# A change to a kernel

A Trainium2 kernel in raw Bass. Each change is traced through the code before it is run; then its result is given, and at the end why.

## The inputs

From the reference program:

~~~python
kernel_name = 'mk_conv_preact_d4_conv_nhwc128_r2_d8515e'
~~~

The reference program's inputs, by name, type and shape:

~~~text
x: float32 [1, 256, 256, 64]
L0_conv_Wa1: float32 [64, 16]
L0_conv_ba1: float32 [16]
L0_conv_Wa2: float32 [64, 16]
L0_conv_ba2: float32 [16]
L0_conv_Wb1: float32 [64, 16]
L0_conv_bb1: float32 [16]
L0_conv_Wb2: float32 [64, 16]
L0_conv_bb2: float32 [16]
L0_conv_ln2_g: float32 [16]
L0_conv_ln2_b: float32 [16]
L0_conv_Wg: float32 [64, 64]
L0_conv_bg: float32 [64]
L0_conv_Wz: float32 [16, 64]
L0_conv_bz: float32 [64]
L1_conv_mask: float32 [1, 256, 256]
L1_conv_pi_w: float32 [64, 64]
L1_conv_gi_w: float32 [64, 64]
L1_conv_pi_b: float32 [64]
L1_conv_gi_b: float32 [64]
L1_conv_po_w: float32 [64, 32]
L1_conv_go_w: float32 [64, 32]
L1_conv_po_b: float32 [64]
L1_conv_go_b: float32 [64]
L1_conv_ni_w: float32 [64]
L1_conv_ni_b: float32 [64]
L1_conv_no_w: float32 [32]
L1_conv_no_b: float32 [32]
L2_conv_norm_in_w: float32 [64]
L2_conv_norm_in_b: float32 [64]
L2_conv_g_in_w: float32 [128, 64]
L2_conv_p_in_w: float32 [128, 64]
L2_conv_g_out_w: float32 [64, 64]
L2_conv_norm_out_w: float32 [64]
L2_conv_norm_out_b: float32 [64]
L2_conv_p_out_w: float32 [64, 64]
L3_conv_src_mask: float32 [1, 256]
L3_conv_norm_scale: float32 [64]
L3_conv_norm_bias: float32 [64]
L3_conv_W_left: float32 [64, 64]
L3_conv_b_left: float32 [64]
L3_conv_W_right: float32 [64, 64]
L3_conv_b_right: float32 [64]
L3_conv_W_lgate: float32 [64, 64]
L3_conv_b_lgate: float32 [64]
L3_conv_W_rgate: float32 [64, 64]
L3_conv_b_rgate: float32 [64]
L3_conv_W_ogate: float32 [64, 64]
L3_conv_b_ogate: float32 [64]
L3_conv_out_norm_scale: float32 [64]
L3_conv_out_norm_bias: float32 [64]
L3_conv_W_out: float32 [64, 64]
L3_conv_b_out: float32 [64]
~~~

## The kernel

This version passes the check below. Parts that the changes do not touch are left out, as marked.

~~~python
from contextlib import ExitStack
import numpy as np
import concourse.bass as bass
from concourse import mybir
F32 = mybir.dt.float32
BF16 = mybir.dt.bfloat16
ALU = mybir.AluOpType
ACT = mybir.ActivationFunctionType
ds = bass.ds
P = 128
N = 256
C = 64
HALF = N * N // 2
T = 512
# ... lines 15 to 18 left out
SB = 5
# ... lines 20 to 28 left out
def constants():
# ... lines 30 to 32 left out
    for at, n in ((K_C64, 64), (K_C32, 32), (K_C16, 16)):
# ... lines 34 to 39 left out
    for t in range(NT):
        if SQUARED_ON_VECTOR(t // 2):
            first = 64 * (t % 2) + 32 * (t % 4 // 2) + 6 * (t // 4 % SB)
            k[first:first + 6, K_UNSHIFT + t // 4 // SB] = 1
# ... lines 44 to 92 left out
class Core:
    def __init__(self, nc, ctx, ins, out):
# ... lines 95 to 104 left out
        self.cols = sb("cols", [P, 9])
# ... lines 106 to 109 left out
        self.fold = sb("fold", [P, 24])
# ... lines 111 to 114 left out
        self.shift = self.fold[:, 12:13]
# ... lines 116 to 125 left out
    def two_banks(self, first):
        return self.banks[:, first:first + 2, :].rearrange("p n x -> p (n x)")
    def products_of(self, nq, n):
        return self.products[nq][:, nq * n:nq * n + nq].rearrange("w v h c x -> (v h c) w x")
    def spread_factors(self, pe, nq, out, parts, k, start=True, stop=True):
# ... lines 131 to 135 left out
        for q in range(nq):
            for h in range(2):
                row = 4 * (nq * (k // 2) + q) + 2 * h + k % 2
                one = self.sel[r, SEL_ROW + row:SEL_ROW + row + 1].broadcast_to([parts.shape[0], n])
                first = 64 * q + n * h
                mm = pe.matmul(out[first:first + n, :], one, parts, start=start, stop=stop)
        return mm
    def area(self, shape, at, dt=F32):
# ... lines 144 to 154 left out
    def sems(self, phase, names):
        if not self.spent or self.spent[-1][0] != phase:
            if len(self.spent) >= 2:
                for s in self.spent[-2][1]:
                    self.nc.gpsimd.sem_clear(s)
            if len(self.spent) >= 3:
                for s in self.spent[-3][1]:
                    self.nc.release_semaphore(s)
            self.spent.append((phase, []))
        found = [self.nc.alloc_semaphore(f"{phase}_{n}") for n in names.split()]
        self.spent[-1][1].extend(found)
        return found
# ... lines 167 to 182 left out
        for name, raw, at in (("g2", "g_in_w", 0), ("p2", "p_in_w", 0), ("go2", "g_out_w", h * C),
                              ("pout", "p_out_w", h * C)):
            put(name, h * C, at, ins[f"L2_conv_{raw}"].T)
        for name, raw, at in (("g3", "lgate", 0), ("g3", "rgate", C), ("p3", "left", 0), ("p3", "right", C),
                              ("go3", "ogate", h * C), ("wout", "out", h * C)):
# ... lines 188 to 195 left out
    layer = {**dict.fromkeys(VECTORS[1:5], "L0"), **dict.fromkeys(VECTORS[5:13], "L1"),
             **dict.fromkeys(VECTORS[13:17], "L2"), **dict.fromkeys(VECTORS[17:], "L3")}
# ... lines 198 to 202 left out
def begin(core):
# ... lines 204 to 208 left out
    xin, at = core.area([BUFS, 2 * KC * C], 0)
    xpix, at = core.area([PAIRED, T], at)
    consts, at = core.area([K_ALL], at)
    zc_t, at = core.area([P], at)
# ... lines 213 to 215 left out
    def columns(names, first=0, last=None):
        at = SLOT[names[0]]
        return core.w[:, at + first:at + (last or len(names)), :].rearrange("p n m -> p (n m)")
    cuts = [(n, a, min(a + 4, len(f[0]))) for n, f in enumerate(FOLDS) for a in range(0, len(f[0]), 4)]
    cut_bank = lambda n: bank[BANKS + n % 2][:, 0:(cuts[n][2] - cuts[n][1]) * P]
    with ExitStack() as ctx:
        (ident_in, weights_in, paired, turned, counted, kept, zc_made, bias_mm, zc_mm, scaled, bias_sb, placed, placed_p, centred,
         cut_kept) = core.sems("begin", "ident_in weights_in paired turned counted kept zc_made bias_mm zc_mm scaled bias_sb "
                               "placed placed_p centred cut_kept")
        landed = core.sems("begin", "in0 in1 in2")
# ... lines 226 to 234 left out
        def _(pe):
# ... lines 236 to 250 left out
            def cut(n):
                f, first, last = cuts[n]
# ... lines 253 to 259 left out
                pe.matmul(cut_bank(n), consts[:, centre:centre + P], columns(names, first, last), start=True,
# ... lines 261 to 292 left out
        def _(act):
# ... lines 294 to 296 left out
            def keep_cut(n):
                f, first, last = cuts[n]
                act.wait_ge(centred, n + 1)
                nc.scalar.copy(columns(FOLDS[f][0], first, last), cut_bank(n)).then_inc(cut_kept, 1)
# ... lines 301 to 307 left out
        def _(pool):
            def constants():
                pool.wait_ge(ident_in, 16)
                pool.wait_ge(weights_in, 48)
                for dst, at, n in ((core.ident, K_ID, P), (core.c64, K_C64, P), (core.grp, K_GRP, P),
                                   (core.summer, K_SUM, WIN), (core.cols, K_EPS5, 9),
# ... lines 314 to 324 left out
def fold_group_norm(core):
    nc, bank = core.nc, core.bank
    f = core.fold
    mean_var, gmean, dev, spread, gvar, r, b = (f[:, 0:2], f[:, 2:3], f[:, 3:4], f[:, 4:5], f[:, 5:6], f[:, 6:7], f[:, 7:8])
    b12, bg = f[:, 8:9], f[:, 9:10]
    w = lambda name: core.w[:, SLOT[name], :]
    with ExitStack() as ctx:
        dve_s, pe_s, pow_s = core.sems("fold0", "dve pe pow")
        block = ctx.enter_context(nc.Block())
        @block.vector
        def _(dve):
# ... lines 336 to 342 left out
            step.done(dve.scalar_tensor_tensor(out=spread, in0=dev, scalar=dev, in1=mean_var[:, 1:2],
                                               op0=ALU.mult, op1=ALU.add))
            dve.wait_ge(pe_s, 2)
            step.done(dve.tensor_scalar(gvar, bank[1][:, 0:1], 0.0, core.cols[:, 0:1], ALU.max, ALU.add))
# ... lines 347 to 354 left out
        def _(pool):
            pool.wait_ge(dve_s, 5)
            pool.tensor_tensor(r, gvar, core.cols[:, 2:3], ALU.pow).then_inc(pow_s, 1)
        @block.tensor
        def _(pe):
# ... lines 360 to 362 left out
            pe.matmul(bank[1][:, 0:1], core.grp[:, :], spread, start=True, stop=True).then_inc(pe_s, 1)
# ... lines 364 to 367 left out
def project0(core, b12):
    nc, bank, xT = core.nc, core.bank, core.xT
    DUOS, RING, OUT = NT // 4, 2, 3
    first, at = core.area([RING, 2 * T], 0)
    prod, at = core.area([RING, 2 * T], at)
    hid, at = core.area([OUT, 2, T], at)
    wst = core.w[:, SLOT["w12"], :]
    b_of = [core.fold[:, 13:14], core.fold[:, 15:16]]
    sides = (slice(0, 64), slice(64, 128))
    group = lambda w, k, h: slice(64 * k + 32 * (1 - h if w else h), 64 * k + 32 * (1 - h if w else h) + 32)
    with ExitStack() as ctx:
        biased, mm, one, two, act_s = core.sems("proj0", "biased mm one two act")
        stored = core.sems("proj0", "st0 st1 st2")
# ... lines 381 to 395 left out
        def _(act):
            def factor(n):
# ... lines 398 to 401 left out
                nc.scalar.activation(first[:, n % RING, :], core.two_banks(4 * (n % RING)), ACT.Identity,
# ... lines 403 to 414 left out
        def _(dve):
# ... lines 416 to 419 left out
            for n in range(DUOS):
# ... lines 421 to 423 left out
                dve.scalar_tensor_tensor(out=prod[:, n % RING, :], in0=core.two_banks(4 * (n % RING) + 2), scalar=b_of[1],
                                         in1=first[:, n % RING, :], op0=ALU.add, op1=ALU.mult).then_inc(two, 1)
# ... lines 426 to 436 left out
class GroupNorm:
    def __init__(self, core, layer, phase, names, sums_w):
        f = core.fold
        self.core, self.layer, self.names, self.sums_w = core, layer, names, sums_w
        self.mean_var, self.gmean, self.dev, self.spread, self.gvar, self.r = (f[:, 0:2], f[:, 2:3], f[:, 3:4], f[:, 4:5],
# ... lines 442 to 444 left out
        (self.steps, self.mean_in, self.gmean_in, self.spread_in, self.var_in, self.rooted, self.mm, self.weighed,
         self.shifts_in, self.scaled, self.shifted) = core.sems(
            phase, "steps mean_in gmean_in spread_in var_in rooted mm weighed shifts_in scaled shifted")
    def on_vector(self, dve):
        core, step = self.core, Steps(self.steps)
# ... lines 450 to 454 left out
        then(dve.tensor_reduce(core.total, core.tile_sums, axis=mybir.AxisListType.X, op=ALU.add))
# ... lines 456 to 458 left out
        if on_vector:
# ... lines 460 to 462 left out
            then(dve.scalar_tensor_tensor(out=self.spread, in0=self.dev, scalar=self.dev, in1=core.subset[:, 1:2],
                                          op0=ALU.mult, op1=ALU.add))
            then(dve.scalar_tensor_tensor(out=core.total[:, 1:2], in0=self.spread, scalar=float(n * T),
                                          in1=core.total[:, 1:2], op0=ALU.mult, op1=ALU.add))
        then(dve.tensor_tensor(self.dev, mean, core.shift, ALU.add))
        then(dve.scalar_tensor_tensor(out=self.spread, in0=self.dev, scalar=-1.0, in1=self.dev, op0=ALU.mult, op1=ALU.mult))
        then(dve.scalar_tensor_tensor(out=var, in0=core.total[:, 1:2], scalar=1.0 / HALF, in1=self.spread,
# ... lines 470 to 474 left out
        dve.scalar_tensor_tensor(out=self.spread, in0=self.dev, scalar=self.dev, in1=var, op0=ALU.mult,
                                 op1=ALU.add).then_inc(self.spread_in, 1)
        dve.wait_ge(self.mm, 2)
        dve.tensor_scalar(self.gvar, core.bank[1][:, 0:1], 0.0, core.cols[:, 0:1], ALU.max, ALU.add).then_inc(self.var_in, 1)
        dve.wait_ge(self.rooted, 1)
# ... lines 480 to 494 left out
        dve.tensor_scalar(self.unshift, core.cols[:, 5:9], self.mean_shifts[:, 1:2], None, ALU.mult).then_inc(self.shifted, 1)
    def on_pool(self, pool):
        pool.wait_ge(self.var_in, 1)
        pool.tensor_tensor(self.r, self.gvar, self.core.cols[:, 2:3], ALU.pow).then_inc(self.rooted, 1)
    def on_tensor(self, pe):
        core = self.core
# ... lines 501 to 503 left out
        pe.matmul(core.bank[1][:, 0:1], core.grp[:, :], self.spread, start=True, stop=True).then_inc(self.mm, 1)
        pe.wait_ge(self.shifts_in, 1)
        pe.matmul(core.bank[6][:, 0:2], core.c64[:, :], self.shifts, start=True, stop=True).then_inc(self.mm, 1)
def project(core, layer, gate_w, value_w, ogate_w):
# ... lines 508 to 519 left out
    h, at = core.area([H, T], 0)
    res, at = core.area([RP, NG, 2 * T], at)
    mean_sq, at = core.area([2, T], max(at, 2 * SLOTS * T))
    sd, at = core.area([2, T], at)
    rec, at = core.area([T], at)
    high, at = core.area([2, T], at, BF16)
    parts, at = core.area([SETS_OF_ROOTS, T], at, BF16)
    sums_w, at = core.area([2, WIN], at)
    later = [core.cols[:, 3 + n:4 + n] for n in range(2)]
    eps = core.cols[:, 1:2] if layer == 3 else core.cols[:, 0:1]
# ... lines 530 to 539 left out
        at = 64 * (q % 2) + 32 * (q // 2)
# ... lines 541 to 545 left out
    with ExitStack() as ctx:
        norm = GroupNorm(core, layer, f"proj{layer}", [n for n in (gate_w, value_w, ogate_w) if n], sums_w)
        (sq_a, sq_v, sum_mm, mean_sb, var_sb, sd_sb, rec_sb, split, fac_mm, h_sb, gate_mm, val_mm, gate_sb,
         val_sb) = core.sems(f"proj{layer}", "sq_a sq_v sum_mm mean_sb var_sb sd_sb rec_sb split fac_mm h_sb gate_mm "
                             "val_mm gate_sb val_sb")
        stored = core.sems(f"proj{layer}", "st0 st1 st2")
        block = ctx.enter_context(nc.Block())
        @block.tensor
        def _(pe):
            def two_tiles(outs, weights, movings, made):
                for out, x, first, second in ((outs[0], movings[0], lower, upper), (outs[1], movings[1], upper, lower)):
                    pe.matmul(out[first, :], weights[lower, lower], x[lower, :], start=True, stop=True)
# ... lines 558 to 579 left out
            def factors(t):
# ... lines 581 to 583 left out
                if t % (4 * SB) == 0:
                    pe.wait_ge(split, 4 * x + 4)
# ... lines 586 to 588 left out
                for n in range(2):
                    first = SEL_IN + 2 * (SB * (t % 4 // 2) + t // 4 % SB)
                    for h, side in enumerate(halves):
                        one = core.sel[halves[n], first + h:first + h + 1].broadcast_to([C, C])
# ... lines 593 to 644 left out
        def _(act):
# ... lines 646 to 658 left out
            def root(x):
                act.wait_ge(var_sb, 2 * x + 2)
                nc.scalar.activation(sd[:, x % 2, :], sd[:, x % 2, :], ACT.Sqrt, bias=eps).then_inc(sd_sb, 1)
# ... lines 662 to 664 left out
            def two_sigmoids(n, name, u, column, count):
                act.wait_ge(gate_mm, n + 2)
                first = (4, 0)[n % 4 // 2] if stacked else 4
                nc.scalar.activation(two_results(u, column), core.two_banks(first), ACT.Sigmoid,
# ... lines 669 to 671 left out
            nc.scalar.activation(core.fold[:, 14:15], core.cols[:, 0:1], ACT.Sqrt)
# ... lines 673 to 701 left out
        def _(pool):
            norm.on_pool(pool)
            for x in range(SETS_OF_ROOTS):
                rest = sd[:, x % 2, :]
                pool.wait_ge(rec_sb, x + 1)
                pool.tensor_scalar(high[:, 0, :], rec, later[0], None, ALU.mult).then_inc(split, 1)
                pool.wait_ge(split, 4 * x + 1)
                pool.tensor_tensor(rest, rec, high[:, 0, :], ALU.subtract).then_inc(split, 1)
                pool.wait_ge(split, 4 * x + 2)
                pool.tensor_scalar(high[:, 1, :], rest, later[1], None, ALU.mult).then_inc(split, 1)
                pool.wait_ge(split, 4 * x + 3)
                pool.tensor_tensor(parts[:, x, :], rest, high[:, 1, :], ALU.subtract).then_inc(split, 1)
        @block.vector
        def _(dve):
# ... lines 716 to 722 left out
            def variance(x):
                dve.wait_ge(mean_sb, x + 1)
                at_least(dve, split, 4 * (x - 1))
# ... lines 726 to 730 left out
            def inverse(x):
                dve.wait_ge(sd_sb, x + 1)
                at_least(dve, split, 4 * x)
# ... lines 734 to 770 left out
            dve.wait_ge(norm.steps, 1)
# ... lines 772 to 830 left out
def mix(core, layer, channels, offsets, turned, turns, cz, rows_out, mask, mask_t, sums):
    nc, bank = core.nc, core.bank
    s1, s2 = sums
    shift, msq = core.fold[:, 11:12], core.fold[:, 8:10]
    SINGLES, RING = 4, 4
# ... lines 836 to 840 left out
    zs, at = core.area([2 * OUT, X], (2 if mask is None else 4) * X)
    ab, at = core.area([4 * RING, X], at)
    sq, at = core.area([2, X], at)
    if turned:
        tt, at = core.area([4, X], at)
    if row_mask:
        columns_mask, at = core.area([N], at)
    mcol = core.fold[:, 12:14]
# ... lines 849 to 856 left out
    def source(o, c, n):
        first = offsets[c >= turned][o] + (c - turned if c >= turned else c)
        return image[:, :, :, first:first + n, :].rearrange("w v h m x -> (v h) w (m x)")
    with ExitStack() as ctx:
        (mask_in, mask_mm, mask_sb, masked_a, masked_b, turn_mm, ta_sb, tb_sb, z_mm, z_sb, sq_sb, s1_sb, s2_sb, begun,
         shifted) = core.sems(f"mix{layer}", "mask_in mask_mm mask_sb masked_a masked_b turn_mm ta_sb tb_sb z_mm z_sb "
                              "sq_sb s1_sb s2_sb begun shifted")
        single = core.sems(f"mix{layer}", " ".join(f"single{c}" for c in range(SINGLES)))
        landed = core.sems(f"mix{layer}", " ".join(f"in{n}" for n in range(RING)))
        stored = core.sems(f"mix{layer}", " ".join(f"st{n}" for n in range(OUT)))
        t_sb = (ta_sb, tb_sb)
        block = ctx.enter_context(nc.Block())
        def places(o, c, n):
            first = o * 2 * RING + c % (2 * RING)
            return ab[:, first:first + n, :]
# ... lines 872 to 899 left out
            wait_rows(sp)
            for c in range(SINGLES):
                load_single(sp, 0, c)
            for g in range(SINGLES // 2, RING):
                load(g)
            for g in range(PAIRS):
                store(g)
                if g + RING < PAIRS:
                    sp.wait_ge(z_mm, 2 * g + 2)
                    load(g + RING)
        @block.tensor
        def _(pe):
            def ready(c, o):
                if masked_load(c):
                    pe.wait_ge(masked_b if o else masked_a, c - turned + 1)
                elif row_mask and o:
                    pe.wait_ge(masked_b, 2 * c + 2)
                else:
                    wait_loaded(pe, c)
            def rows_of(r, c):
                return slice(r * P, r * P + P) if turns_of(c)[0] else slice(r, N, 2)
            def inner(kk, c):
                return slice(kk * P, kk * P + P) if turns_of(c)[1] else slice(kk, N, 2)
            def turn(c):
                for o in range(2):
                    if turns_of(c)[o]:
                        ready(c, o)
                        at_least(pe, t_sb[o], c - 1)
                        x = loaded(o, c).rearrange("p (h k) -> p h k", h=2)
                        for kk in range(2):
                            for r in range(2):
                                mm = pe.transpose(TB[o][c % 2][:, kk * N + r * P:kk * N + r * P + P],
                                                  x[:, r, inner(kk, c)], core.ident[:, :])
                        mm.then_inc(turn_mm, 1)
            def product(c):
                for o in range(2):
                    if turns_of(c)[o]:
                        pe.wait_ge(t_sb[o], c + 1)
                    else:
                        ready(c, o)
                at_least(pe, sq_sb, c - 1)
                a, x = operand(0, c), operand(1, c)
                for r in range(2):
                    for kk in range(2):
                        mm = pe.matmul(ZB[c % 2][:, r * N:r * N + N], a[:, kk, rows_of(r, c)], x[:, kk, :],
                                       start=(kk == 0), stop=(kk == 1))
                mm.then_inc(z_mm, 1)
            if layer == 1:
                pe.wait_ge(mask_in, 16)
                for kk in range(2):
                    for r in range(2):
                        mm = pe.transpose(MB[:, kk * N + r * P:kk * N + r * P + P], mask[:, r, kk * P:kk * P + P],
                                          core.ident[:, :])
                mm.then_inc(mask_mm, 1)
            for c in range(channels):
                turn(c)
                if c:
                    product(c - 1)
            product(channels - 1)
        @block.scalar
        def _(act):
            def turned_a(c):
                if turns_of(c)[0] and not masked_turn:
                    act.wait_ge(turn_mm, nturn * c + 1)
                    at_least(act, z_mm, c - 1)
                    nc.scalar.copy(turned_to(0, c), TB[0][c % 2][:, :]).then_inc(ta_sb, 1)
            def out(c):
                act.wait_ge(z_mm, c + 1)
                if c % 2 == 0:
                    at_least(act, stored[c // 2 % OUT], 16 * (c // 2 // OUT))
                at_least(act, s1_sb, c - 2 * OUT + 1)
                nc.scalar.copy(zs[:, c % (2 * OUT), :], ZB[c % 2][:, :]).then_inc(z_sb, 1)
            def square(c):
                if c == 0:
                    act.wait_ge(shifted, 2)
                at_least(act, s2_sb, c - 1)
                nc.scalar.activation(sq[:, c % 2, :], ZB[c % 2][:, :], ACT.Square, bias=shift).then_inc(sq_sb, 1)
            if layer == 1:
                act.dma_start(mask, core.ins["L1_conv_mask"].rearrange("a (p e) k -> p (a e) k", e=2)).then_inc(mask_in, 16)
            if layer == 3:
# ... lines 980 to 985 stand in the diff
            for c in range(channels):
                turned_a(c)
                if c:
                    out(c - 1)
                    square(c - 1)
            out(channels - 1)
            square(channels - 1)
        @block.vector
        def _(dve):
            flat_mask = mask.rearrange("p h k -> p (h k)") if mask is not None else None
            def masked(c):
                if masked_load(c):
                    wait_loaded(dve, c)
                    for o, made in enumerate((masked_a, masked_b)):
                        dve.tensor_tensor(loaded(o, c), loaded(o, c), flat_mask, ALU.mult).then_inc(made, 1)
                if row_mask:
                    wait_loaded(dve, c)
                    for kk in range(2):
                        x = loaded(1, c)[:, kk * N:kk * N + N]
                        dve.tensor_scalar(x, x, msq[:, kk:kk + 1], None, ALU.mult).then_inc(masked_b, 1)
            def turned_b(c):
                for o in range(2):
                    if not turns_of(c)[o] or not (masked_turn or o):
                        continue
                    dve.wait_ge(turn_mm, nturn * c + 1 + (o if turns[0] else 0))
                    at_least(dve, z_mm, c - 1)
                    blocks = lambda ap: ap.rearrange("q (k r p) -> q k r p", k=2, r=2)
                    to, turned_bank = blocks(turned_to(o, c)), blocks(TB[o][c % 2][:, :])
                    if o:
                        to = turned_to(o, c).rearrange("q (k p r) -> q k r p", k=2, r=2)
                    if masked_turn:
                        made = dve.tensor_tensor(to, turned_bank, blocks(mask_t), ALU.mult)
                    else:
                        made = dve.tensor_copy(to, turned_bank)
                    made.then_inc(t_sb[o], 1)
            def summed(c):
                dve.wait_ge(z_sb, c + 1)
                if c == 0:
                    dve.tensor_reduce(shift, zs[:, 0, :], axis=mybir.AxisListType.X, op=ALU.add).then_inc(shifted, 1)
                    dve.wait_ge(shifted, 1)
                    dve.tensor_scalar(shift, shift, -1.0 / X, None, ALU.mult).then_inc(shifted, 1)
                at_least(dve, s1_sb, c)
                dve.tensor_tensor(s1, s1, zs[:, c % (2 * OUT), :], ALU.add).then_inc(s1_sb, 1)
                dve.wait_ge(sq_sb, c + 1)
                at_least(dve, s2_sb, c)
                dve.tensor_tensor(s2, s2, sq[:, c % 2, :], ALU.add).then_inc(s2_sb, 1)
            dve.memset(s1, 0.0).then_inc(begun, 1)
            dve.memset(s2, 0.0).then_inc(begun, 1)
            if layer == 1:
                dve.wait_ge(mask_mm, 1)
                dve.tensor_copy(mask_t, MB[:, :]).then_inc(mask_sb, 1)
                dve.wait_ge(mask_sb, 1)
            if layer == 3:
                dve.wait_ge(mask_in, 32)
                dve.tensor_tensor(msq, mcol, mcol, ALU.mult).then_inc(mask_sb, 1)
                for k in range(2):
                    dve.tensor_scalar(mask[:, k, :], columns_mask, mcol[:, k:k + 1], None, ALU.mult).then_inc(mask_sb, 1)
                dve.wait_ge(mask_sb, 1)
            dve.wait_ge(begun, 2)
            for c in range(2):
                masked(c)
            for c in range(channels):
                if c + 2 < channels:
                    masked(c + 2)
                turned_b(c)
                if c:
                    summed(c - 1)
            summed(channels - 1)
    return [(s, 16 * len(range(n, PAIRS, OUT))) for n, s in enumerate(stored)]
class Roots:
    def __init__(self, core, layer, cz, mask, sums, spread, at, parts_at=None):
        X = 2 * N
        self.core, self.layer, self.cz, self.spread = core, layer, cz, spread
        self.s1, self.s2 = sums
        self.mask = mask.rearrange("p h k -> p (h k)")
        self.root, at = core.area([X], at)
        self.var, at = core.area([X], at)
        self.rec, at = core.area([X], at)
# ... lines 1064 to 1077 stand in the diff
            core.nc.scalar.activation(core.fold[:, 22 + self.layer:23 + self.layer], core.cols[:, 0:1], ACT.Sigmoid)
    def copies(self, act, q):
        act.wait_ge(self.split, 3)
        for n in range(3):
# ... lines 1082 to 1095 stand in the diff
        if self.layer == 3:
            dve.wait_ge(self.masked, 1)
            dve.scalar_tensor_tensor(out=var, in0=var, scalar=0.0, in1=self.mask_sq, op0=ALU.max,
                                     op1=ALU.mult).then_inc(self.ready, 1)
        else:
            dve.tensor_scalar(var, var, 0.0, None, ALU.max).then_inc(self.ready, 1)
        dve.wait_ge(self.rooted, 1)
        then(dve.reciprocal(rec, self.root))
        if self.layer == 3:
            then(dve.tensor_tensor(rec, rec, self.mask, ALU.mult))
        dve.tensor_copy(three[:, 0, :], rec).then_inc(self.split, 1)
        dve.wait_ge(self.split, 1)
        then(dve.tensor_tensor(var, rec, three[:, 0, :], ALU.subtract))
        dve.tensor_copy(three[:, 1, :], var).then_inc(self.split, 1)
        dve.wait_ge(self.split, 2)
        dve.tensor_tensor(three[:, 2, :], var, three[:, 1, :], ALU.subtract).then_inc(self.split, 1)
    def first_copies(self, dve):
        dve.wait_ge(self.split, 3)
        for n in range(3):
            dve.tensor_copy(self.spread[32 * n:32 * n + 32, 0, :],
                            self.three[0:32, n, :]).then_inc(self.first, 1)
    def first_factors(self, pe, nq, outs):
        for n in range(3):
            pe.wait_ge(self.split, n + 1)
            for k, out in enumerate(outs):
                made = self.core.spread_factors(pe, nq, out, self.three[0:32, n, :], k, start=n == 0, stop=n == 2)
                if n == 2:
# ... lines 1123 to 1129 stand in the diff
    nc, bank, xT = core.nc, core.bank, core.xT
    cz = C // nq
    UNITS, IN, RING, LAG = NT // nq, 3, 4, 4
    per_quadrant = UNITS // 4
    out_w = {0: [f"wz{q}" for q in range(4)], 1: ["po0", "po1"], 2: ["pout"]}[layer]
    stored_gate = layer == 2
    counts_on_vector = core.counted_on_vector[layer]
    FAC, GB, OB = bank[0:2], bank[2:4], bank[4:8]
    term, at = core.area([RING, T], 0)
    z, at = core.area([IN, 2, T], 4 * T)
    gate, at = core.area([IN, 2, T] if stored_gate else [RING, T], at)
    spread, at = core.area([4, T], at, BF16)
    squares, at = core.area([2, T], at)
    w = lambda name: core.w[:, SLOT[name], :]
    bias = lambda name: core.bias[:, BIAS[name]:BIAS[name] + 1]
    out_b = bias(out_w[0])
    gate_b = bg if layer == 0 else bias("go0") if layer == 1 else None
    tile = lambda t: 2 * nq * (t // nq // 2) + t // nq % 2 + 2 * (t % nq)
    columns = lambda t: xT[:, tile(t) * T:tile(t) * T + T]
    own_rows = lambda q: slice(q * 2 * cz, (q + 1) * 2 * cz)
    with ExitStack() as ctx:
        roots = Roots(core, layer, cz, mask, sums, spread, at)
        fac_mm, zn_sb, gate_mm, gate_sb, out_mm, term_sb, x_sb, shifted, sq_sb, counted = core.sems(
            f"last{layer}", "fac_mm zn_sb gate_mm gate_sb out_mm term_sb x_sb shifted sq_sb counted")
        landed = core.sems(f"last{layer}", "in0 in1 in2")
        gates_in = core.sems(f"last{layer}", "gate0 gate1 gate2")
        block = ctx.enter_context(nc.Block())
        @block.sync
        def _(sp):
            def load_gates(i):
                sp.dma_start(gate[:, i % IN, :, :].rearrange("p j t -> p (j t)"),
                             core.gate_d[:, 2 * i * T:2 * i * T + 2 * T]).then_inc(gates_in[i % IN], 16)
            if stored_gate:
                for i in range(IN):
                    load_gates(i)
            for s, n in products_out:
                sp.wait_ge(s, n)
            for i in range(UNITS // 2):
                b = i % IN
                at_least(sp, out_mm, 2 * nq * (i - IN + 1))
                sp.dma_start(z[:, b, :, :], core.products_of(nq, i)).then_inc(landed[b], 16)
                if stored_gate and i >= IN:
                    sp.wait_ge(term_sb, 2 * (i - IN + 1))
                    load_gates(i)
        @block.tensor
        def _(pe):
            def factor(s):
                if s >= UNITS:
                    return
                x, k = s // per_quadrant, s % per_quadrant
                if s == 2 or x and k == 0:
                    roots.wait_spread(pe, x)
                at_least(pe, zn_sb, s - 1)
                core.spread_factors(pe, nq, FAC[s % 2], spread[:, x, :], k).then_inc(fac_mm, 1)
            def gate_product(t, weights, moving):
                at_least(pe, gate_sb, t - 1)
                pe.matmul(GB[t % 2][:, :], weights, moving, start=True, stop=True).then_inc(gate_mm, 1)
            def out_product(t, moving):
                at_least(pe, term_sb, t - 3)
                r = own_rows(t % nq)
                pe.matmul(OB[t % 4][:, :], w(out_w[t % nq])[r, :], moving[r, :], start=True, stop=True).then_inc(out_mm, 1)
            def unit(s):
                tiles = range(nq * s, nq * s + nq)
                moving = z[:, s // 2 % IN, s % 2, :]
                if layer == 0:
                    for t in tiles[0:2]:
                        gate_product(t, w("wg"), columns(t))
                pe.wait_ge(zn_sb, s + 1)
                if layer == 1:
                    for t in tiles:
                        r = own_rows(t % nq)
                        gate_product(t, w(f"go{t % nq}")[r, :], moving[r, :])
                for t in tiles:
                    out_product(t, moving)
                if layer == 0:
                    for t in tiles[2:4]:
                        gate_product(t, w("wg"), columns(t))
            for made in roots.first_factors(pe, nq, FAC):
                made.then_inc(fac_mm, 1)
            for s in range(UNITS):
                if s:
                    factor(s + 1)
                unit(s)
        @block.scalar
        def _(act):
            def gated(t):
                act.wait_ge(gate_mm, t + 1)
                at_least(act, term_sb, t - RING + 1)
                nc.scalar.activation(gate[:, t % RING, :], GB[t % 2][:, :], ACT.Sigmoid, bias=gate_b).then_inc(gate_sb, 1)
            def square_sum(t):
                if t in counts_on_vector:
                    return
                act.wait_ge(x_sb, t + 1)
                if t == 0:
                    act.wait_ge(shifted, 3)
                    act.wait_ge(counted, 1)
                n = t - sum(c < t for c in counts_on_vector)
                at_least(act, sq_sb, n - 1)
                nc.scalar.activation(squares[:, n % 2, :], columns(t), ACT.Square, bias=core.shift,
                                     accum_out=core.tile_sums[:, 1, t:t + 1]).then_inc(sq_sb, 1)
            roots.on_scalar(act)
            for t in range(NT + LAG):
                if t < NT and not stored_gate:
                    gated(t)
                if t >= LAG:
                    square_sum(t - LAG)
                if t in (4, 7, 10):
# ... lines 1237 to 1242 stand in the diff
        @block.vector
        def _(dve):
            def first_shift():
                dve.wait_ge(x_sb, 1)
                dve.bn_stats(core.first_tile, columns(0)).then_inc(shifted, 1)
                dve.wait_ge(shifted, 1)
                dve.bn_aggr(core.total, core.first_tile).then_inc(shifted, 1)
                dve.wait_ge(shifted, 2)
                dve.tensor_scalar(core.shift, core.total[:, 0:1], -1.0, None, ALU.mult).then_inc(shifted, 1)
            def statistics(t):
                if t in counts_on_vector:
                    n = counts_on_vector.index(t)
                    dve.wait_ge(x_sb, t + 1)
                    dve.bn_stats(core.tile_stats[:, 6 * n:6 * n + 6], columns(t)).then_inc(counted, 1)
            def normed(s):
                if s >= UNITS:
                    return
                zt = z[:, s // 2 % IN, s % 2, :]
                if s % 2 == 0:
                    dve.wait_ge(landed[s // 2 % IN], 16 * (s // 2 // IN) + 16)
                dve.wait_ge(fac_mm, s + 1)
                dve.tensor_tensor(zt, FAC[s % 2][:, :], zt, ALU.mult).then_inc(zn_sb, 1)
            def gate_of(t):
                if not stored_gate:
                    dve.wait_ge(gate_sb, t + 1)
                    return gate[:, t % RING, :]
                if t % 2 == 0:
                    dve.wait_ge(gates_in[t // 2 % IN], 16 * (t // 2 // IN) + 16)
                return gate[:, t // 2 % IN, t % 2, :]
            roots.on_vector(dve)
            dve.memset(core.tile_sums[:, 1, :], 0.0).then_inc(counted, 1)
            normed(0)
            roots.first_copies(dve)
            for s in range(UNITS):
                normed(s + 1)
                for t in range(nq * s, nq * s + nq):
                    gt = gate_of(t)
                    dve.wait_ge(out_mm, t + 1)
                    at_least(dve, x_sb, t - RING + 1)
                    dve.scalar_tensor_tensor(out=term[:, t % RING, :], in0=OB[t % 4][:, :], scalar=out_b, in1=gt,
                                             op0=ALU.add, op1=ALU.mult,
                                             accum_out=core.tile_sums[:, 0, t:t + 1]).then_inc(term_sb, 1)
                    if t == 2:
                        first_shift()
                    if t >= 3:
                        statistics(t - 3)
            for t in range(NT - 3, NT):
                statistics(t)
def finish_out(core, mask, sums, products_out):
    nc, bank, xT = core.nc, core.bank, core.xT
    KC = 8
    PAIRS = NT // 2
    TERMS, RES, IN = 6, 4, 3
    FAC, GB, OB, TR = bank[0:2], bank[2:4], bank[4:6], bank[6:8]
    term, at = core.area([TERMS, T], 0)
    z, at = core.area([IN, 2, T], at)
    gate, at = core.area([IN, 2, T], at)
    spread, at = core.area([4, T], at, BF16)
    res, parts_at = core.area([RES, 2 * KC * C], at)
    w = lambda name: core.w[:, SLOT[name], :]
    vec = lambda name: core.vec[:, VEC[name]:VEC[name] + 1]
    lower, upper = slice(0, C), slice(C, 2 * C)
    dst = core.out.rearrange("a (v h r) (n k) c -> h v (a r n) (k c)", h=2, r=4, k=KC)
    with ExitStack() as ctx:
        roots = Roots(core, 3, C, mask, sums, spread, at, parts_at)
        fac_mm, zn_sb, cen_mm, term_sb, out_mm, y_sb, x_sb, turn_mm, kept = core.sems(
            "last3", "fac_mm zn_sb cen_mm term_sb out_mm y_sb x_sb turn_mm kept")
        landed = core.sems("last3", "in0 in1 in2")
        gates_in = core.sems("last3", "gate0 gate1 gate2")
        stored = core.sems("last3", "st0 st1 st2 st3")
        block = ctx.enter_context(nc.Block())
        @block.sync
        def _(sp):
            def load(u):
                at_least(sp, cen_mm, 2 * (u - IN) + 2)
                sp.dma_start(z[:, u % IN, :, :], core.products_of(1, u)).then_inc(landed[u % IN], 16)
            def load_gates(u):
                at_least(sp, term_sb, 2 * (u - IN) + 2)
                sp.dma_start(gate[:, u % IN, :, :].rearrange("p j t -> p (j t)"),
                             core.gate_d[:, u * 2 * T:u * 2 * T + 2 * T]).then_inc(gates_in[u % IN], 16)
# ... lines 1323 to 1331 left out
        def _(pe):
            def two_tiles(outs, weights, movings, made):
                for out, x, first, second in ((outs[0], movings[0], lower, upper), (outs[1], movings[1], upper, lower)):
                    pe.matmul(out[first, :], weights[lower, lower], x[lower, :], start=True, stop=True)
                    pe.matmul(out[second, :], weights[upper, upper], x[upper, :], start=True,
                              stop=True).then_inc(made, 1)
            def factors(u):
                q, j = 2 * u // JP, 2 * u % JP
                if u == 1 or q and j == 0:
                    roots.wait_spread(pe, q)
                at_least(pe, zn_sb, 2 * u)
                for n in range(2):
                    core.spread_factors(pe, 1, FAC[n], spread[:, q, :], j + n).then_inc(fac_mm, 1)
# ... lines 1345 to 1352 left out
            def turn(u):
                pe.wait_ge(x_sb, 2 * u + 2)
                for half in range(2):
                    at_least(pe, kept, 2 * (u - 1) + half + 1)
                    for k in range(4):
                        first = u * 2 * T + 4 * half + k
                        mm = pe.transpose(TR[half][:, k * P:(k + 1) * P], xT[:, first:(u + 1) * 2 * T:KC],
                                          core.ident[:, :])
                    mm.then_inc(turn_mm, 1)
            for made in roots.first_factors(pe, 1, FAC):
# ... lines 1363 to 1373 left out
        def _(act):
# ... lines 1375 to 1391 left out
            roots.on_scalar(act)
            for u in range(1, PAIRS + 3):
# ... lines 1394 to 1397 left out
                if u in (2, 3, 4):
                    roots.copies(act, u - 1)
# ... lines 1400 to 1402 left out
        def _(pool):
            roots.on_pool(pool)
# ... lines 1405 to 1409 left out
        def _(dve):
# ... lines 1411 to 1424 left out
            roots.on_vector(dve)
            normed(0)
            roots.first_copies(dve)
# ... lines 1428 to 1431 left out
def build(nc, ins, out):
    with ExitStack() as ctx:
        core = Core(nc, ctx, ins, out)
        sums = [core.area([2 * N], n * 2 * N)[0] for n in range(2)]
        mask, at = core.area([2, N], 2 * 2 * N)
# ... lines 1437 to 1441 left out
        finish(core, 0, 4, bg, mask, sums, out)
        rows = project(core, 1, "gi", "pi", None)
        out = mix(core, 1, 32, [(0, 16), (32, 48)], 16, (True, True), 32, rows, mask, mask_t, sums)
        finish(core, 1, 2, None, mask, sums, out)
        rows = project(core, 2, "g2", "p2", "go2")
        out = mix(core, 2, C, [(0, C)], C, (True, True), 64, rows, None, None, sums)
        finish(core, 2, 1, None, mask, sums, out)
        rows = project(core, 3, "g3", "p3", "go3")
        out = mix(core, 3, C, [None, (0, C)], 0, (False, False), 64, rows, mask, None, sums)
        finish_out(core, mask, sums, out)
# ... lines 1452 to 1467 left out
~~~

## The check

Each version is built for the chip and then run in the instruction-level simulator with its race detector on. The run must end, and the outputs must be finite and agree with the reference within bounds. A version can fail by a data race, a semaphore race, a deadlock, NaN or inf, wrong values, a read of memory that it has not written, or a refusal by the build. The simulator fills memory that was never written with NaN and refuses most reads of bytes that still belong to an earlier tile.

## Change 1, to the kernel above

~~~diff
--- before.py
+++ after.py
@@ -980,6 +980,7 @@
                 m = core.ins["L3_conv_src_mask"]
                 act.dma_start(mcol, m.rearrange("a (p e) -> p (a e)", e=2)).then_inc(mask_in, 16)
                 act.dma_start(columns_mask, m.broadcast_to([P, N])).then_inc(mask_in, 16)
+            nc.scalar.activation(core.fold[:, 14:15], core.cols[:, 0:1], ACT.Sqrt)
             wait_rows(act)
             for c in range(SINGLES):
                 load_single(act, 1, c)
@@ -1064,14 +1065,13 @@
         self.three, at = core.area([3, X], parts_at or at, BF16)
         if layer == 3:
             self.mask_sq, at = core.area([X], at)
-        self.squared, self.ready, self.rooted, self.split, self.first, self.others, self.steps, self.masked = core.sems(
-            f"last{layer}", "squared ready rooted split first others steps masked")
+        self.squared, self.ready, self.rooted, self.split, self.first, self.others, self.steps, self.masked, self.cleared = core.sems(
+            f"last{layer}", "squared ready rooted split first others steps masked cleared")
     def on_scalar(self, act):
         core = self.core
         eps = core.cols[:, 1:2] if self.layer == 3 else core.cols[:, 0:1]
         core.nc.scalar.activation(self.root, self.s1, ACT.Square, scale=1.0 / self.cz,
                                   bias=core.fold[:, 11:12]).then_inc(self.squared, 1)
-        core.nc.scalar.activation(core.fold[:, 14:15], core.cols[:, 0:1], ACT.Sqrt)
         act.wait_ge(self.ready, 1)
         core.nc.scalar.activation(self.root, self.var, ACT.Sqrt, bias=eps).then_inc(self.rooted, 1)
         if self.layer < 2:
@@ -1082,14 +1082,17 @@
             self.core.nc.scalar.copy(self.spread[32 * n:32 * n + 32, q, :],
                                      self.three[32 * q:32 * q + 32, n, :]).then_inc(self.others, 1)
     def on_pool(self, pool):
-        pool.tensor_tensor(self.mask_sq, self.mask, self.mask, ALU.mult).then_inc(self.masked, 1)
+        if self.layer == 3:
+            pool.tensor_tensor(self.mask_sq, self.mask, self.mask, ALU.mult).then_inc(self.masked, 1)
+            pool.wait_ge(self.masked, 1)
+        pool.memset(self.spread[96:128, :, :], 0.0).then_inc(self.cleared, 1)
+        pool.wait_ge(self.cleared, 1)
     def on_vector(self, dve):
         step = Steps(self.steps)
         var, rec, three = self.var, self.rec, self.three
         def then(ins):
             step.done(ins)
             step.wait(dve)
-        dve.memset(self.spread[96:128, :, :], 0.0).then_inc(self.first, 1)
         dve.wait_ge(self.squared, 1)
         then(dve.scalar_tensor_tensor(out=var, in0=self.s2, scalar=1.0 / self.cz, in1=self.root, op0=ALU.mult,
                                       op1=ALU.subtract))
@@ -1123,7 +1126,8 @@
                     yield made
     def wait_spread(self, pe, q):
         if q == 0:
-            pe.wait_ge(self.first, 4)
+            pe.wait_ge(self.cleared, 1)
+            pe.wait_ge(self.first, 3)
         else:
             pe.wait_ge(self.others, 3 * q)
 def finish(core, layer, nq, bg, mask, sums, products_out):
@@ -1237,6 +1241,7 @@
                     roots.copies(act, t // 3)
         @block.gpsimd
         def _(pool):
+            roots.on_pool(pool)
             for t in range(NT):
                 pool.wait_ge(term_sb, t + 1)
                 pool.tensor_tensor(columns(t), columns(t), term[:, t % RING, :], ALU.add).then_inc(x_sb, 1)
~~~

### Trace

1. The hunks in order.
- H1, `mix` scalar block: adds `activation(core.fold[:, 14:15], core.cols[:, 0:1], ACT.Sqrt)` before `wait_rows(act)`. It has no wait and no increment, writes `fold` column 14 and reads `cols` column 0.
- H2, `Roots.__init__`: one more semaphore, `cleared`, in phase `last{layer}`.
- H3, `on_scalar`: removes the warm-up Sqrt into `fold[:, 14:15]` that stood between the Square and the `ready` wait.
- H4, `on_pool`: the `mask_sq` product is now under `layer == 3` and followed by `wait_ge(masked, 1)`. It adds a memset of `spread[96:128, :, :]` with `cleared` +1, then `wait_ge(cleared, 1)`.
- H5, `on_vector`: removes the same memset and its `first` +1.
- H6, `wait_spread(q == 0)`: `first >= 4` becomes `cleared >= 1` and `first >= 3`.
- H7, `finish` gpsimd block: calls `roots.on_pool(pool)` before the add loop.

2. H5 and H6, counts. Before, `first` got 1 from the memset and 3 from `first_copies`, total 4. Now `first_copies` alone gives 3 and TensorE waits for 3, the full count. `cleared` gets one increment and two waits for 1 (GpSimd, TensorE). Both waits can be met by that increment only.

3. H6, is the memset ordered before TensorE reads `spread`? In `finish`, `factor(s)` is called with s = 2 first (`if s: factor(s + 1)`, loop s = 1). There x = 0 and `s == 2` calls `wait_spread(pe, 0)`. Units 0 and 1 come from `first_factors`, which reads `three[0:32, n, :]`, not `spread`. For layer 0, UNITS = 64/4 = 16 if NT = HALF/T = 64, per_quadrant = 4; s = 4, 8, 12 wait on `others` after the `cleared` wait has already passed on the same queue. In `finish_out`, `u == 1` does the same. The read is closed by `pe.wait_ge(self.cleared, 1)`.

4. H4, legality. `spread` is an SBUF area in BF16, shape [4, T] per partition, partitions 96 to 127. The Trainium skill, page "GPSIMD Engine Reference", lists `memset` among the engine's operations and bars only PSUM. The operand starts at a quadrant boundary. The other writers of `spread` use partitions `32 * n:32 * n + 32` for n = 0..2, that is 0 to 95, so they do not overlap.

5. H4, does the memset hit bytes still in use within the block? In `finish`, `spread` lies after `term`, `z` and `gate` and before `squares` and the Roots areas. For layer 0 `z` starts at 4T = 2048, beyond `sums` at 0 to 1024 and `mask` at 1024 to 1536 (elements). `spread` lies further still. The VectorE memset was the first instruction of that engine in the block, with no wait; the GpSimd memset is likewise ordered only by the block start. Earlier-phase DMA stores from `zs` (`products_out`) may still be in flight. For layer 0, X = 512: `zs` starts at 2X = 1024 and spans 2·OUT·X; `spread` starts at 2048 + 3072 + 2048 = 7168 fp32 elements. OUT and the body of `area` are left out, so the overlap cannot be computed. The moved memset has the same bytes and the same lack of a wait on those stores as the old one, so it stands in the same relation to them.

6. H4, neighbours on GpSimd. For layer 3 the product writes `mask_sq`, and `wait_ge(masked, 1)` holds the memset until it completes. `masked` has a single increment, also waited by VectorE at 1. `wait_ge(cleared, 1)` then separates the memset from the following loop. For layers 0 to 2, `mask_sq` does not exist and `mask` slices are not touched by `on_pool`, because of the new `if`. H7 adds no wait on another engine, so no cycle forms: the add loop waits on `term_sb`, which depends on TensorE, which waits on `cleared`, raised before that loop.

7. H2. One more semaphore per `last` phase. `sems` keeps about three phases alive; `finish` holds 9 + 10 + 3 + 3 = 25, `mix` 15 + 4 + 4 + OUT, `project` 11 + 14 + 3 = 28. This is far below the 256 per core that the Trainium skill states on its page "Trainium Kernel Development and Optimization". `cleared` is cleared with its phase like the others.

8. H3, waits removed. The removed Sqrt carried none. The Square writes `root` and raises `squared`; VectorE reads `root`, raises `ready`; the second Sqrt writes `root` after `wait_ge(self.ready, 1)`. That chain is intact. Table loads are placed by the compiler back end per the Trainium skill, page "ScalarE: Activation LUTs", so losing the warm-up alters timing, not values. `Square` sits among the cheap functions of that page's budget table.

9. H1, who else touches `fold` column 14 in the `mix` block? `shift` is column 11, `msq` columns 8 and 9, `mcol` columns 12 and 13, since `12:14` excludes 14. The layer 3 DMA into `mcol` is issued just before on the ScalarE queue and writes columns 12 and 13 only, bytes 48 to 55; the Sqrt writes bytes 56 to 59. They are adjacent and disjoint. `project0` keeps `b_of` in columns 13 and 15, not 14. The input `cols[:, 0:1]` was written in `begin` and is read as eps in earlier phases; its value is a positive epsilon, so the result is finite, and nothing printed reads column 14.

10. H1, write after write on ScalarE. The previous writer of column 14 is the warm-up Sqrt in `project` (`nc.scalar.activation(core.fold[:, 14:15], ...)`), with no increment, in the preceding block. Before the change, the sequence was `project` Sqrt, `mix` block, `on_scalar` Sqrt, and then the next `project` Sqrt in the block directly after `finish`. So two unsignalled writes in adjacent blocks already occurred (finish of layer 0, then project 1). Beyond that pattern, `project` contains later ScalarE instructions such as `root` and `two_sigmoids` that raise semaphores after the warm-up, and a block boundary lies between. The new order is `project` Sqrt, then `mix` Sqrt one block later, then the next `project` Sqrt two blocks later. Within one block there is one write only. For layer 0, whether `project0` writes column 14 lies in lines left out.

11. Values. `spread` rows 96 to 127 are zero before TensorE reads them, as before. Nothing else in the arithmetic changes.

12. Weighing. No fault is certain on the printed lines. The riskiest new access is the GpSimd memset of `spread[96:128]` against TensorE's read, closed by `pe.wait_ge(self.cleared, 1)`. Next is the unsignalled Sqrt into column 14, disjoint from `mcol` and separated from other writers by block boundaries. A residual chance of a race report rests on those boundaries. The version is expected to pass.

Verdict before the run: it passes the check (chance of passing: 85 in 100).

### Result

The version passed the check. It also gave the right result on a Trainium2 chip.

## Why change 1 passed

A near version failed with a data race:

~~~text
RaceCondition: Serialization hazard (Pool instruction with Q7 core 0 writing SBUF partitions 96-111 then Pool instruction with Q7 core 6 writing SBUF partitions 96-111): the earlier instruction is Pool instruction #77 and engine Pool is only synchronized with Pool instructions through #76 when the current instruction issues; two Q7 cores both reading, or both writing, the same 16 SBUF partitions at the same time can corrupt data and hang the Pool engine (seen on trn2 hardware). Make the Pool engine wait for the earlier instruction's completion before it issues the current one.
Earlier instruction:
[cut]
~~~

From that version to this one:

~~~diff
--- before.py
+++ after.py
@@ -1066,6 +1066,6 @@
         if layer == 3:
             self.mask_sq, at = core.area([X], at)
-        self.squared, self.ready, self.rooted, self.split, self.first, self.others, self.steps, self.masked = core.sems(
-            f"last{layer}", "squared ready rooted split first others steps masked")
+        self.squared, self.ready, self.rooted, self.split, self.first, self.others, self.steps, self.masked, self.cleared = core.sems(
+            f"last{layer}", "squared ready rooted split first others steps masked cleared")
     def on_scalar(self, act):
         core = self.core
@@ -1085,5 +1085,7 @@
         if self.layer == 3:
             pool.tensor_tensor(self.mask_sq, self.mask, self.mask, ALU.mult).then_inc(self.masked, 1)
-        pool.memset(self.spread[96:128, :, :], 0.0).then_inc(self.first, 1)
+            pool.wait_ge(self.masked, 1)
+        pool.memset(self.spread[96:128, :, :], 0.0).then_inc(self.cleared, 1)
+        pool.wait_ge(self.cleared, 1)
     def on_vector(self, dve):
         step = Steps(self.steps)
@@ -1125,5 +1127,6 @@
     def wait_spread(self, pe, q):
         if q == 0:
-            pe.wait_ge(self.first, 4)
+            pe.wait_ge(self.cleared, 1)
+            pe.wait_ge(self.first, 3)
         else:
             pe.wait_ge(self.others, 3 * q)
~~~

The weak place was the memset of `spread[96:128, :, :]`, now on GpSimd and followed there by the add into `columns(t)`. The deciding rule comes from the message: two Pool instructions whose different Q7 cores write the same 16 partitions need a completion wait. The rule is stated for partitions, not bytes, and `spread` and `xT` are different buffers.

The message is cut before any operands. The likely pair is the memset (core 0, partitions 96-111) followed by the full-width add (core 6, as 6 × 16 = 96). In the near version the first add waited only for `term_sb` 1. That count comes through `unit(0)`, which TensorE issues before it reaches `wait_spread` at `s == 2`, so nothing tied the add to the memset. `pool.wait_ge(self.cleared, 1)` closes this. `pool.wait_ge(self.masked, 1)` guards the reverse order in layer 3, product then memset; its removal alone is not run. In the original kernel the memset ran on VectorE, so this pair did not exist.

On trn2 this has been seen to corrupt data and hang the engine, as the message says; the near version was not run on a chip.

The trace in hindsight. The forecast was right. Step 6 decided it by naming `wait_ge(cleared, 1)` between the memset and the add loop, but it gave no Q7-core reason. One claim there is false for the first adds: `term_sb` "depends on TensorE, which waits on `cleared`". TensorE issues `unit(0)` before `factor(2)`, so `term_sb` 1 does not depend on that wait, and the GpSimd wait alone protects the pair. Step 12 ranked the TensorE read as riskiest, while the near run failed on a Pool pair. Steps 5 and 10 rested on left-out lines and on likeness to the passing code. The pass shows no race report for the memset against the `zs` stores, or for the column 14 writes.

To carry over. When a write to a partition range that does not start at 0 moves onto GpSimd, check that a wait on the earlier instruction's completion, an explicit drain or a block boundary stands between it and each neighbouring GpSimd write in which a different Q7 core writes those partitions, even when the two write different buffers.
